# A change to a kernel

A Trainium2 kernel in raw Bass. Each change is traced through the code before it is run; then its result is given, and at the end why.

## The inputs

From the reference program:

~~~python
kernel_name = 'mk_adj_ffn_d2_adj_r2_b4b8c9'
~~~

The reference program's inputs, by name, type and shape:

~~~text
x: float32 [4096, 256]
adj: float32 [4096, 4096]
L0_gnn_W: float32 [256, 256]
L0_gnn_b: float32 [256]
L0_ffn_Wg: float32 [256, 8]
L0_ffn_bg: float32 [8]
L0_ffn_W1: float32 [8, 256, 1024]
L0_ffn_b1: float32 [8, 1024]
L0_ffn_W2: float32 [8, 1024, 256]
L0_ffn_b2: float32 [8, 256]
L1_gnn_W: float32 [256, 256]
L1_gnn_b: float32 [256]
~~~

## The kernel

This version passes the check below. Parts that the changes do not touch are left out, as marked.

~~~python
import concourse.bass as bass
from concourse import mybir
P = 128
T = 4096
NT = T // P
D = 256
DC = D // P
F = 1024
FC = F // P
E = 8
G = 8
NG = NT // G
SWEEP = 1024
NS = T // SWEEP
OT = SWEEP // P
# ... lines 16 to 37 left out
BIT = [(0, 2, 1, 3)[i % 4] + (HIGH.bit_length() - 1) * (i // 4) for i in range(OT)]
# ... lines 39 to 41 left out
    def __init__(self, eng, sem, base=0):
        self.eng, self.sem, self.base, self.n = eng, sem, base, 0
# ... lines 44 to 51 left out
def program(nc, x, adjT, W0, b0, Wg, bg, W1, b1t, W2, b2, WL, bL, identity, upper, out):
    adj_bits = nc.dram_tensor("adj_bits", [NS, P, NT, P // 2], I32, kind="Internal").ap()
# ... lines 54 to 74 left out
    before = keep("before", [P, P], F32)
# ... lines 76 to 92 left out
    degp = keep("degp", [P, NS, NT], F32)
# ... lines 94 to 110 left out
    pb = [nc.alloc_psum_tensor(f"bank{i}", [P, 512], F32) for i in range(8)]
    sems = {}
    def sem(name):
        if name not in sems:
            sems[name] = nc.alloc_semaphore(name)
        return sems[name]
# ... lines 117 to 164 left out
    seen = w("seen", [P, NS, 2, 4 * P], F16)
    seen_hi = w("seen_hi", [P, NS, 2, 4 * P], F16)
    seen_i = w("seen_i", [P, 2, 4 * P], I32)
    assert OT == 8 and NT // 2 < HIGH
# ... lines 169 to 178 left out
    assert 2 * W2_UNIT0 == NS * NJG
# ... lines 180 to 193 left out
    other = lambda s: pb[4 * ((s + 1) % 2):4 * ((s + 1) % 2) + 4]
    COUNT_BANK = 0
    assert NS % 2 == 0 and COUNT_BANK < 4
# ... lines 197 to 203 left out
    with nc.Block() as block:
        @block.sync
        def _(sp):
# ... lines 207 to 211 left out
            with sp.Fori(0, 2) as h:
                with sp.Fori(0, NS // 2) as k:
                    with sp.Fori(0, NJG) as jg:
                        for b in range(JU):
                            sp.wait_ge(sem("adj_h_ready"), h * (NS // 2 * NT) + k * NT + jg * JU + b + 1)
                            sp.dma_start(adj_f[b][:, :], adj_v[ds(jg * JU + b, 1), :, ds(h * (NS // 2 * SWEEP) + k * SWEEP, SWEEP)]
                                         .rearrange("a p i -> p (a i)")).then_inc(sem(f"adj_f_full{b}"), 16)
                        sp.wait_ge(sem("w1_lo"), h * (NS // 2 * NJG) + k * NJG + jg + 1)
                        sp.dma_start(half_v, W1_half[ds(h, 1), ds(k * NJG + jg, 1)].rearrange("a b p f -> p (a b f)")
                                     ).then_inc(sem("w1_loaded"), 16)
            sp.wait_ge(sem("adj_h_ready"), NS * NT + JU)
# ... lines 223 to 225 left out
        def _(pool):
# ... lines 227 to 268 left out
            for s in range(1, NS):
# ... lines 270 to 276 left out
        def _(v):
# ... lines 278 to 394 left out
            for s in range(1, NS):
# ... lines 396 to 398 left out
            split_seen(NS - 1)
        @block.scalar
        def _(a):
# ... lines 402 to 456 left out
            for s in range(NS):
# ... lines 458 to 464 left out
                for i in range(OT // 2):
                    n = s * OT + 2 * i
                    a.copy(agg[:, n:n + 2, :].rearrange("p a d -> p (a d)"), mine(s)[i][:, :]).then_inc(sem("sums_taken"), 1)
            a.wait_ge(sem("word_stored"), 16 * NS * NJG + 16)
        @block.tensor
        def _(pe):
# ... lines 471 to 487 left out
            def tile_sums(s, turn, jg, b):
                pe.wait_ge(sem("adj_h_ready"), turn * JU + b + 1 + JU)
                for i in range(OT):
# ... lines 491 to 511 left out
            for s in range(1, NS):
                if s >= 2:
                    pe.wait_ge(sem("sums_taken"), (s - 1) * (OT // 2))
# ... lines 515 to 518 left out
            pe.wait_ge(sem("sums_taken"), (NS - 1) * (OT // 2))
            for n in range(NT):
                s, i = n // OT, n % OT
                if i == 0:
                    pe.wait_ge(sem("v_seen"), 3 * s + 3)
                parts = [(seen_hi, 0)] if i >= OT // 2 else [(seen, 0), (seen_hi, 1)]
# ... lines 525 to 535 left out
    both = w("both", [P, NT, E], F32)
# ... lines 537 to 965 left out
    own = w("own", [P, NT, D], F32)
# ... lines 967 to 1008 left out
    assert HALF * 2 == OT and OT == G
    mine = lambda s: pb[4 * (s % 2):4 * (s % 2) + 4]
    other = lambda s: pb[4 * ((s + 1) % 2):4 * ((s + 1) % 2) + 4]
    with nc.Block() as block:
        @block.sync
        def _(sp):
# ... lines 1015 to 1020 left out
            for s in range(2, NS):
# ... lines 1022 to 1028 left out
        def _(pool):
# ... lines 1030 to 1048 left out
            for s in range(1, NS):
                pool.wait_ge(sem("rows_ready"), s)
                with pool.Fori(0, HALF) as jg:
                    for i in range(2):
                        n = (jg + (s - 1) * HALF) * 2 + i
                        pool.wait_ge(sem("pT_ps_ready"), n + 1)
                        pool.tensor_copy(xn[:, i, :], own[:, ds(n, 1), :].rearrange("p a d -> p (a d)")
# ... lines 1056 to 1058 left out
            add_rest(NS - 1)
            pool.wait_ge(sem("out_stored"), 16 * (NG - 1))
        @block.vector
        def _(v):
            v.sem_inc(sem("pT_lo_ready"), 2)
# ... lines 1064 to 1074 left out
            def unpack(s, t, i):
                v.wait_ge(sem(f"bits_loaded{s % 2}"), s // 2 * 16 + 16)
                v.wait_ge(sem("flags_used"), (t + s * NJG) * JU + JU)
                for k in range(OT):
# ... lines 1079 to 1082 left out
            def take_sums(s):
                v.wait_ge(sem("flags_used"), (s + 1) * NT + 2 * JU)
                for i in range(OT):
                    n = s * OT + i
                    last = v.scalar_tensor_tensor(out=own[:, n, :], in0=mine(s)[i // 2][:, (i % 2) * D:(i % 2 + 1) * D],
                                                  scalar=dinv_y[:, n:n + 1], in1=own[:, n, :], op0=ALU.mult, op1=ALU.add)
                    last.then_inc(sem("row_ready"), 1)
                v.wait_ge(sem("row_ready"), (s + 1) * OT)
                v.sem_inc(sem("rows_ready"), 1)
            def low_part(n, i, bank):
                v.wait_ge(sem("pT_hi_ready"), n + 1)
                v.wait_ge(sem("proj_ps_ready"), n + 1)
                v.tensor_tensor(pT_lo[:, i, :, :].rearrange("p c n -> p (c n)"), bank[:, 0:D],
                                pT_hi[:, i, :, :].rearrange("p c n -> p (c n)"), ALU.subtract).then_inc(sem("pT_lo_ready"), 1)
            def add_bias(n, i, bank):
                v.wait_ge(sem("proj_ps_ready"), n + 1 + 2)
                v.wait_ge(sem("x3_ready"), n + 1)
                v.scalar_tensor_tensor(out=proj[:, i, :], in0=bank[:, 0:D], scalar=1.0 / WS, in1=bL_all[:, :],
                                       op0=ALU.mult, op1=ALU.add).then_inc(sem("proj_ready"), 1)
# ... lines 1102 to 1115 left out
                st.wait()
                v.sem_inc(sem("z_ready"), 1)
                yield
                st.link(v.scalar_tensor_tensor(out=hot[:, :, :], in0=z[:, :, ALU_LO:ALU_LO + 48], scalar=0.5,
                                               in1=rank[:, :].unsqueeze(1).broadcast_to([P, G, 48]),
                                               op0=ALU.is_gt, op1=ALU.mult))
                st.link(v.tensor_reduce(top[:, :, :], hot[:, :, :].rearrange("p g (t k) -> p g t k", t=3), AX, ALU.max))
                st.link(v.tensor_scalar(idx[:, :, :], top[:, :, :], -1.0, 16.0, ALU.mult, ALU.add))
                st.link(v.scalar_tensor_tensor(out=idx_i[:, :, :], in0=top[:, :, :], scalar=0.0, in1=idx[:, :, :],
                                               op0=ALU.is_gt, op1=ALU.mult))
                st.link(v.tensor_copy(idx[:, :, :], idx_i[:, :, :]))
                st.link(v.scalar_tensor_tensor(out=val_i[:, :], in0=idx[:, :, 1], scalar=16.0, in1=idx[:, :, 0],
                                               op0=ALU.mult, op1=ALU.add))
                st.did(v.tensor_tensor(sh_i[:, 0, :], val_i[:, :], idx_i[:, :, 2], ALU.logical_shift_left))
                st.did(v.tensor_tensor(sh_i[:, 1, :], val_i[:, :], idx_i[:, :, 2], ALU.logical_shift_right))
                yield
                st.did(v.tensor_scalar(flag[:, :, 0], z[:, :, MARK], 0.5, None, ALU.is_gt))
                st.did(v.tensor_scalar(flag[:, :, 1:3], z[:, :, OP_SHL:OP_SHR + 1], 0.5, None, ALU.is_gt))
                st.wait()
                st.link(v.tensor_single_scalar(sh_i[:, 0, :], sh_i[:, 0, :], 255, ALU.bitwise_and))
                st.did(v.tensor_copy(sh_f[:, :, :], sh_i[:, :, :]))
                st.did(v.tensor_tensor(act2[:, 0, :], flag[:, :, 0], flag[:, :, 1], ALU.mult))
                st.link(v.tensor_tensor(act2[:, 1, :], flag[:, :, 0], flag[:, :, 2], ALU.mult))
                st.link(v.tensor_tensor(val[:, :], act2[:, 0, :], act2[:, 1, :], ALU.is_lt))
                st.link(v.tensor_tensor(res[:, :], act2[:, 0, :], sh_f[:, 0, :], ALU.mult))
                st.link(v.tensor_tensor(sh_f[:, 0, :], val[:, :], sh_f[:, 1, :], ALU.mult))
                st.link(v.tensor_tensor(res[:, :], res[:, :], sh_f[:, 0, :], ALU.add))
                st.link(v.tensor_scalar(res_i[:, :], res[:, :], 0.0, 255.0, ALU.max, ALU.min))
                st.did(v.tensor_single_scalar(nib_i[:, :, 0], res_i[:, :], 15, ALU.bitwise_and))
                st.did(v.tensor_single_scalar(nib_i[:, :, 1], res_i[:, :], 4, ALU.arith_shift_right))
                st.link(v.tensor_tensor(act2[:, 0, :], act2[:, 0, :], val[:, :], ALU.add))
                st.did(v.tensor_scalar(act2[:, 1, :], act2[:, 0, :], 2.0, None, ALU.mult))
                st.link(v.tensor_copy(nib[:, :, :], nib_i[:, :, :]))
                yield
                st.link(v.tensor_tensor(add32[:, :, :, :], step16[:, :].unsqueeze(1).unsqueeze(1).broadcast_to([P, G, 2, 16]),
                                        nib[:, :, :].unsqueeze(3).broadcast_to([P, G, 2, 16]), ALU.is_equal))
                flat = add32[:, :, :, :].rearrange("p g t k -> p g (t k)")
                st.link(v.tensor_tensor(flat, flat, act2[:, 1, :].unsqueeze(2).broadcast_to([P, G, 32]), ALU.mult))
                st.link(v.tensor_tensor(z[:, :, OUTPUT_LO:OUTPUT_LO + 32], z[:, :, OUTPUT_LO:OUTPUT_LO + 32], flat, ALU.add))
                hit = slice(OUTPUT_LO, OUTPUT_LO + 32)
                st.link(v.tensor_tensor(x_sb[:, n:n + G, hit], x_sb[:, n:n + G, hit], z[:, :, hit], ALU.add))
                v.sem_inc(sem("out_ready"), 1)
            for s in range(NS):
                if s == 0:
                    with v.Fori(0, NG) as g:
                        n = g * G
                        st = Steps(v, sem("v_norm2"), g * (NORM_STEPS + 1))
                        v.wait_ge(sem("x2_loaded"), g * 16 + 16)
                        norm_stats(v, st, lambda b: x_sb[:, ds(n + b, 1), :].rearrange("p a d -> p (a d)"), "n2_", g)
                        st.link(v.scalar_tensor_tensor(out=scale[:, :], in0=rstd[:, :], scalar=YS, in1=dinv[:, ds(n, G)],
                                                       op0=ALU.mult, op1=ALU.mult))
                        assert st.n == NORM_STEPS + 1
                        for k in range(G):
                            v.wait_ge(sem("feat_ready"), n + k + 1)
                            v.wait_ge(sem("own_ready"), n + k + 1)
                            v.tensor_scalar(scaled[:, k % 2, :], x_sb[:, ds(n + k, 1), :].rearrange("p a d -> p (a d)"),
                                            mv[:, k, 0:1], scale[:, k:k + 1], ALU.subtract, ALU.mult).then_inc(sem("scaled_ready"), 1)
                            if k % JU == JU - 1:
                                unpack(0, g * (G // JU) + k // JU, k // JU)
                    continue
                unpack(s, 0, 0)
                take_sums(s - 1)
                with v.Fori(0, HALF // 2) as jp:
                    for t in range(2):
                        n = (jp * 2 + t) * 2 + (s - 1) * OT
                        unpack(s, jp * 2 + (t + 1), (t + 1) % 2)
                        for i in range(2):
                            low_part(n + i, i, other(s)[i])
                        for i in range(2):
                            add_bias(n + i, i, other(s)[2 + i])
                        for i in range(2):
                            add_relu(n + i, i)
                parts = finish_rows(s - 1, Steps(v, sem(f"v_norm3_{s - 1}")))
                for t in range(HALF + 1, NJG):
                    unpack(s, t, t % 2)
                    next(parts)
                for _ in parts:
                    pass
            take_sums(NS - 1)
            n = (NS - 1) * OT
            st = Steps(v, sem(f"v_norm3_{NS - 1}"))
            for k in range(OT + 3):
                if k < OT:
                    low_part(n + k, k % 2, other(NS)[k % 2])
                if 1 <= k <= OT:
                    add_bias(n + k - 1, (k - 1) % 2, other(NS)[2 + (k - 1) % 2])
                if 2 <= k <= OT + 1:
                    add_relu(n + k - 2, k % 2)
                if k >= 3:
                    v.wait_ge(sem("x3_ready"), n + k - 3 + 1 + 2)
                    tile_stats(v, st, k - 3, x_sb[:, n + k - 3, :])
            for _ in finish_rows(NS - 1, st, tilewise=True):
                pass
        @block.scalar
        def _(a):
            def high_part(n, i, bank):
                a.wait_ge(sem("pT_ps_ready"), n + 1 + 2)
                a.wait_ge(sem("proj_ps_ready"), n + 1)
                a.copy(pT_hi[:, i, :, :].rearrange("p c n -> p (c n)"), bank[:, 0:D]).then_inc(sem("pT_hi_ready"), 1)
            a.sem_inc(sem("own_ready"), 2)
            a.wait_ge(sem("dinv_y_ready"), 1)
            with a.Fori(0, NG) as g:
                n = g * G
                norm_root(a, "n2_", g)
                for k in range(G):
                    a.wait_ge(sem("scaled_ready"), n + k + 1)
                    a.copy(feat[:, ds(n + k, 1), 0, :].rearrange("p a d -> p (a d)"), scaled[:, k % 2, :]
                           ).then_inc(sem("feat_hi_ready"), 1)
                    a.activation(own[:, ds(n + k, 1), :].rearrange("p a d -> p (a d)"), scaled[:, k % 2, :], ACT.Copy,
                                 scale=dinv_own[:, ds(n + k, 1)]).then_inc(sem("own_ready"), 1)
            for s in range(1, NS):
                with a.Fori(0, HALF) as jg:
                    for k in range(2):
                        high_part((jg + (s - 1) * HALF) * 2 + k, k, other(s)[k])
                norm_root(a, "n3_", s - 1)
            for k in range(OT):
                high_part((NS - 1) * OT + k, k % 2, other(NS)[k % 2])
            norm_root(a, "n3_", NS - 1)
        @block.tensor
        def _(pe):
            pe.sem_inc(sem("flags_used"), 2 * JU)
            pe.sem_inc(sem("pT_ps_ready"), 2)
            pe.sem_inc(sem("proj_ps_ready"), 2)
            def tile_sums(s, t, i, b):
                if b == 0:
                    pe.wait_ge(sem("flags_ready"), t + (s * NJG + 1 + 2))
                if s == 0:
                    pe.wait_ge(sem("feat_ready"), t * JU + (b + 1 + 2))
                for k in range(OT):
                    for h in range(2):
                        last = pe.matmul(mine(s)[k // 2][:, (k % 2) * D:(k % 2 + 1) * D], flags[i][:, b, k * P:(k + 1) * P],
                                         feat[:, ds(t * JU + b, 1), h, :].rearrange("p a d -> p (a d)"),
                                         start=False, stop=False, skip_group_check=True)
                last.then_inc(sem("flags_used"), 1)
            def turn_over(n, src, bank):
                pe.wait_ge(sem("pT_lo_ready"), n + 1)
                transpose_tile(pe, src, bank).then_inc(sem("pT_ps_ready"), 1)
            def project(n, i, bank):
                pe.wait_ge(sem("pT_lo_ready"), n + 1 + 2)
                pe.wait_ge(sem("proj_ready"), n + 1)
                product(pe, bank, pT_hi[:, i, :, :], pT_lo[:, i, :, :], wLs).then_inc(sem("proj_ps_ready"), 1)
            for s in range(NS):
                if s >= 2:
                    pe.wait_ge(sem("row_ready"), (s - 1) * OT)
                    pe.wait_ge(sem("proj_ready"), (s - 1) * OT + 2)
                for bank in mine(s):
                    pe.matmul(bank[:, :], zeros16[:, :], w0s[:, :, 0, :], start=True, stop=False, skip_group_check=True)
                with pe.Fori(0, HALF // 2) as jp:
                    for t in range(2):
                        turn = jp * 2 + t
                        n = turn * 2 + (s - 1) * OT
                        tile_sums(s, turn, t, 0)
                        tile_sums(s, turn, t, 1)
                        if s:
                            for i in range(2):
                                pe.wait_ge(sem("own_copied"), n + i + 1)
                                turn_over(n + i, xn[:, i, :], other(s)[i])
                        tile_sums(s, turn, t, 2)
                        tile_sums(s, turn, t, 3)
                        if s:
                            for i in range(2):
                                project(n + i, i, other(s)[2 + i])
                with pe.Fori(0, HALF // 2) as jp:
                    for t in range(2):
# ... lines 1280 to 1288 stand in the diff
def kernel(x, adj, L0_gnn_W, L0_gnn_b, L0_ffn_Wg, L0_ffn_bg, L0_ffn_W1, L0_ffn_b1, L0_ffn_W2, L0_ffn_b2, L1_gnn_W, L1_gnn_b):
    import numpy as np
    import concourse.bacc as bacc
    from concourse.bass_utils import run_bass_kernel_spmd
    arrays = {
        "x": np.asarray(x),
        "adjT": np.asarray(adj).T,
        "W0": np.asarray(L0_gnn_W), "b0": np.asarray(L0_gnn_b),
        "Wg": np.asarray(L0_ffn_Wg), "bg": np.asarray(L0_ffn_bg),
        "W1": np.asarray(L0_ffn_W1),
        "b1t": np.asarray(L0_ffn_b1).reshape(E, FC, P).transpose(2, 0, 1).reshape(P, E * FC),
        "W2": np.asarray(L0_ffn_W2), "b2": np.asarray(L0_ffn_b2),
        "WL": np.asarray(L1_gnn_W).T, "bL": np.asarray(L1_gnn_b),
        "identity": np.eye(P, dtype=np.float32),
        "upper": np.triu(np.ones((P, P), np.float32), 1),
    }
    arrays = {f"in_{k}": np.ascontiguousarray(a) for k, a in arrays.items()}
    nc = bacc.Bacc("TRN2", target_bir_lowering=False, num_devices=1)
    args = [nc.dram_tensor(k, a.shape, mybir.dt.from_np(a.dtype), kind="ExternalInput").ap() for k, a in arrays.items()]
    out = nc.dram_tensor("out", (T, D), F32, kind="ExternalOutput").ap()
    program(nc, *args, out)
    r = run_bass_kernel_spmd(nc, [arrays], core_ids=[0])
    return r.results[0]["out"]
~~~

## The check

Each version is built for the chip and then run in the instruction-level simulator with its race detector on. The run must end, and the outputs must be finite and agree with the reference within bounds. A version can fail by a data race, a semaphore race, a deadlock, NaN or inf, wrong values, a read of memory that it has not written, or a refusal by the build. The simulator fills memory that was never written with NaN and refuses most reads of bytes that still belong to an earlier tile. The race detector takes semaphore waits and drains, with what follows from them, as order. Queue order serves between TensorE's matmuls and transposes, except in the row-tile case below; on another engine it does not order a compute instruction's write after an earlier compute instruction's read, whatever the distance. It also counts as data races, when nothing orders them, two engines on one PSUM bank and 32-partition quadrant, reads included; two matmuls from different row tiles of one tiling mode into one bank and quadrant; and two Pool instructions in which different Q7 cores both read or both write the same 16 partitions, the cores being counted from each operand's start partition. A wait on an engine's compute instruction covers its earlier compute instructions. Most reads of SBUF or PSUM bytes last written under another tensor's name are refused, padding included.

## Change 1, to the kernel above

~~~diff
--- before.py
+++ after.py
@@ -1280,9 +1280,9 @@
                         for b in range(JU):
                             tile_sums(s, jp * 2 + (t + HALF), t, b)
             n = (NS - 1) * OT
-            pe.wait_ge(sem("rows_ready"), NS)
             for k in range(OT + 1):
                 if k < OT:
+                    pe.wait_ge(sem("row_ready"), n + k + 1)
                     turn_over(n + k, own[:, n + k, :], other(NS)[k % 2])
                 if k:
                     project(n + k - 1, (k - 1) % 2, other(NS)[2 + (k - 1) % 2])
~~~

### Trace

1. The diff has one file region, in the tensor engine's tail after the sweep loop. The removed line is `pe.wait_ge(sem("rows_ready"), NS)`, a single wait before the tail. The added line is `pe.wait_ge(sem("row_ready"), n + k + 1)` inside `if k < OT`, before `turn_over(n + k, own[:, n + k, :], other(NS)[k % 2])`. Touched: semaphores `rows_ready` and `row_ready`, the tensor `own`, and PSUM banks `other(NS)[0..1]`. No shapes or allocations alter.

2. Constants. T=4096, NT=32, NS=4, OT=8, and HALF=4 from `assert HALF * 2 == OT`. In the tail, n = 3*8 = 24 and k runs 0 to 8. The new waits are for `row_ready` at 25, 26, ..., 32.

3. Is the counter right for the data? `take_sums(3)` writes `own[:, 24+i, :]` and each instruction does `last.then_inc(sem("row_ready"), 1)`. Sweeps 0 to 2 give 24, so value 25 means row tile 24 is complete and 32 means row tile 31 is. Only Vector increments this semaphore in the printed lines, and the increment rides on the producing instruction. The read of `own[:, 24+k, :]` is therefore covered, and the total of 32 meets the last wait. The Vector engine's own waits in `take_sums(3)` are `flags_used` >= 4*32 + 2*JU, met by matmuls issued before the tail, so no cycle forms there.

4. What else did the removed wait cover? `v.wait_ge(sem("row_ready"), (s + 1) * OT)` followed by `v.sem_inc(sem("rows_ready"), 1)` makes `rows_ready` = 4 only after all eight instructions of `take_sums(3)` have finished, including their PSUM reads. The destination banks therefore need checking.

5. Bank numbers. `mine = lambda s: pb[4 * (s % 2):4 * (s % 2) + 4]`, so `mine(3)` is banks 4 to 7. `other(NS)` has (4+1)%2 = 1, so it is also banks 4 to 7. The tail's transposes go into the very banks that hold the last sweep's sums. `take_sums(3)` reads `mine(3)[i // 2]`: i=0,1 from bank 4, i=2,3 from bank 5, i=4,5 from bank 6, i=6,7 from bank 7.

6. First trip, k=0. Tensor passes at `row_ready` 25, when i=0 alone is known finished. `turn_over(24, ..., other(4)[0])` targets bank 4. Vector's next instruction, i=1, reads bank 4, columns 256 to 511, on all partitions. Does another wait hold the transpose back? `turn_over` has `pe.wait_ge(sem("pT_lo_ready"), n + 1)`, which is 25. The semaphore starts at 2 from `v.sem_inc(sem("pT_lo_ready"), 2)`, and `low_part` for tiles 0 to 23 brings it to 26 before `take_sums(3)` begins. The wait is already met and closes nothing.

7. Second trip, k=1. `row_ready` 26 says i=0 and i=1 are finished. `pT_lo_ready` needed is 26, also met. The transpose goes into bank 5, whose sums i=2 and i=3 have yet to take. `low_part` reads its transposed tile from `bank[:, 0:D]`, so the transposed data must lie in the columns that i=2 needs. This is an overwrite of unread sums as well as a bank conflict.

8. Middle and last trips. For k=2, `pT_lo_ready` must reach 27, which needs `low_part(24, ...)`, issued by Vector after `take_sums(NS - 1)` and its closing wait. From there the transposes are ordered after every sum read. `project(24, 0, other(4)[2])` waits for `pT_lo_ready` 27 too, so bank 6 is safe. At k=7 the wait of 32 is met long before. The exposure is confined to k=0 and k=1.

9. Could the printed order of Vector save k=0? The eight `scalar_tensor_tensor` instructions have no wait between them, and nothing on Tensor waits for the i=1 read. The Trainium skill's page "PSUM — Partial Sum Buffer" says a TensorE write and a VectorE read in one bank and quadrant at once are a collision, disjoint columns included, with guarding needed by bank and quadrant. The body of `transpose_tile` is left out; the tail calls it with only the tile and the bank, and no printed wait supplies the order.

10. Remaining semaphores. `rows_ready` still feeds Pool's waits `pool.wait_ge(sem("rows_ready"), s)` and its increments are untouched. The changed wait matches only ordered Vector increments, so no semaphore race appears. `own` was already the transpose source, so operands do not change legality.

11. Weighing. Unordered accesses to bank 4 (k=0 against i=1) and bank 5 (k=1 against i=2,3) exist whatever the timing, and are met before any output comparison. Wrong values from lost sums would be a later consequence. The forecast is a data race report on PSUM in the final `take_sums`.

Verdict before the run: it fails with a data race (chance of passing: 3 in 100).

### Result

The version failed with a data race.

~~~text
PsumBankConflict: PSUM bank conflict (core 0): PE WRITE(bank4) and the earlier DVE READ(bank4) both use PSUM bank 4, partitions 0-31, and nothing orders them: the earlier instruction is DVE instruction #2151 and engine PE is only synchronized with DVE instructions through #2150.
Prior Instruction I-6640 : DVE TensorScalarPtr out=[dt.float32@own_5355_set+6400:[[8192, 128], [1, 256]]] in=[dt.float32@bank4_set+256:[[512, 128], [1, 256]], dt.float32@dinv_y_5363_set+25:[[32, 128], [1, 1]], dt.float32@own_5355_set+6400:[[8192, 128], [1, 256]]] op0=AluOpType.mult reverse0=False op1=AluOpType.add reverse1=False apply_transpose=False is_tensor_scalar_addr=False is_scalar_tensor_tensor=True is_tensor_tensor_scan=False negate_second_output=False  update:S[row_ready]++1
Current Instruction I-9456 :  PE Matmult wait:S[pT_lo_ready]>=25 out=[dt.float32@bank4_set:[[512, 128], [1, 128]]] in=[dt.float32@ident_49_set:[[128, 128], [1, 128]], dt.float32@own_5355_set+6144:[[8192, 128], [1, 128]]] start_tensor_calc=True stop_tensor_calc=True is_transpose=True tile_size=(128, 128) tile_position=(0, 0) 
~~~

## Trying a fix

Step 6 found it: PE's write is the k=0 transpose of tile 24, and DVE #2151 is i=1 (`dinv_y` column 25, `bank4` offset 256), while PE knows only #2150. Step 7 is the same slip in bank 5. A repair that keeps these banks must wait out each bank's two sums.

~~~diff
--- before.py
+++ after.py
@@ -1283,5 +1283,5 @@
             for k in range(OT + 1):
                 if k < OT:
-                    pe.wait_ge(sem("row_ready"), n + k + 1)
+                    pe.wait_ge(sem("row_ready"), n + min(2 * k + 2, OT))
                     turn_over(n + k, own[:, n + k, :], other(NS)[k % 2])
                 if k:
~~~

The waits become 26, 28, 30, then 32: bank 4 is free after i=1 and bank 5 after i=3, and every wait also covers row n + k. The total of 32 is reached, since `take_sums(3)` needs only `flags_used`, so no deadlock arises. From k=2 `pT_lo_ready` already orders the banks. The remaining risk is a second conflict between early `high_part` work and left-out code; it looks small. Chance of passing: 92 in 100.

The patched version passed the check.

The run confirms that bank order was what the change lacked; the patched version was not run on a chip. The patch cures the fault: the transposes at k=0 and k=1 wait for two and four sums, and can still precede the rest. What it gives up is starting after one and two. The larger counts from k=2 add nothing, since `pT_lo_ready` already orders those trips. The bank 5 half was not tested alone.

## Why change 1 failed

The deciding rule is that two engines may not use one PSUM bank and 32-partition quadrant at once, whatever the columns; the check and the PSUM skill page both state it. Before the change, `rows_ready` >= NS kept it, because it follows all eight sums. A chip is at risk too: the PSUM page reports error 1004 and wrong reads on overlap, and an early transpose into bank 5 could overwrite untaken sums (not run).

The trace in hindsight. The forecast was right. Steps 5 and 6 decided it, and the message names the pair that step 6 describes. The counts hold on recounting: 2 + 24 = 26 for `pT_lo_ready`, 27 needed at k=2, and 24 + 8 = 32 for `row_ready`. The bank 5 exposure of step 7 was not reported, since the message stops at bank 4; the patched version closes it with a wait for 28 at k=1. Step 9 noted that the body of `transpose_tile` is left out; the message shows the reported transpose carrying only the wait on `pT_lo_ready`. Its remark that nothing on Tensor waits for the i=1 read holds only up to the k=0 transpose: the k=1 wait for 26 does count that read, too late for bank 4. Step 3, and the fix after it, leave out the closing wait of `take_sums(3)` for `row_ready` 32; its own eight sums meet that wait, so the finding of no cycle stands.

To carry over. When a wait for a whole batch is narrowed to one per item, check what else the batch wait protected: here, the PSUM banks about to be written, in whatever columns, compared by number with those the batch is still reading.
